# Reworking the token-id scatter: ready-made token ids per image, two slot buffers, a split scatter on GpSimd, and reordered VectorE and Sync work

A Trainium2 kernel in raw Bass, reviewed for correctness before it was run.

## The reference

~~~python
import numpy as np
import jax
import jax.numpy as jnp
def _softmax(x, axis=-1):
    return jax.nn.softmax(x, axis=axis)
def _gelu(x):
    return jax.nn.gelu(x, approximate=True)
def _silu(x):
    return jax.nn.silu(x)
def _sigmoid(x):
    return jax.nn.sigmoid(x)
def _layernorm(x, axis=-1, eps=1e-05):
    m = jnp.mean(x, axis=axis, keepdims=True)
    v = jnp.var(x, axis=axis, keepdims=True)
    return (x - m) / jnp.sqrt(v + eps)
def _scatter_add(tgt, idx, src, axis=0):
    return tgt.at[idx].add(src)
def _segment_sum(src, seg, n):
    return jax.ops.segment_sum(src, seg, n)
kernel_name = 'mk_conv_attn_hybrid_d2_conv_nchw256_r2_dcbaa4'
def setup_inputs(seed: int=0):
    np.random.seed(seed)
    _w = jnp.asarray
    def _rec_inputs():
        import jax
        import jax.numpy as jnp
        _gk = jax.random.key(seed)
        x = -0.0002928 + 1 * jax.random.normal(jax.random.fold_in(_gk, 1), (4, 128, 32, 32), jnp.float32)
        return x
    x = _rec_inputs()
    def _L0_conv_setup():
        import jax, jax.numpy as jnp
        import numpy as np
        B, C, H, W = (4, 128, 32, 32)
        DQK = C // 8
        key = jax.random.key(seed)
        ks = jax.random.split(key, 8)
        std = 1.0 / np.sqrt(C)
        x = jax.random.normal(ks[0], (B, C, H, W), dtype=jnp.float32)
        Wq = jax.random.normal(ks[1], (DQK, C), dtype=jnp.float32) * std
        bq = jnp.zeros((DQK,), dtype=jnp.float32)
        Wk = jax.random.normal(ks[2], (DQK, C), dtype=jnp.float32) * std
        bk = jnp.zeros((DQK,), dtype=jnp.float32)
        Wv = jax.random.normal(ks[3], (C, C), dtype=jnp.float32) * std
        bv = jnp.zeros((C,), dtype=jnp.float32)
        gamma = jax.random.normal(ks[4], (1,), dtype=jnp.float32) * 0.1
        return {'x': x, 'Wq': Wq, 'bq': bq, 'Wk': Wk, 'bk': bk, 'Wv': Wv, 'bv': bv, 'gamma': gamma}
    _L0_conv_all = _L0_conv_setup()
    _L0_conv_in = {k: v for k, v in _L0_conv_all.items() if k in ('Wq', 'bq', 'Wk', 'bk', 'Wv', 'bv', 'gamma')}
    del _L0_conv_all
    def _L1_attn_setup():
        import jax, jax.numpy as jnp
        import numpy as np
        B, N, DIM, H, R = (8, 2048, 128, 8, 32)
        key = jax.random.key(seed)
        k0, k1, k2, k3 = jax.random.split(key, 4)
        x = jax.random.normal(k0, (B, N, DIM), jnp.float32)
        qkv_w = jax.random.normal(k1, (DIM, 2 * H * DIM), jnp.float32) * 0.02
        qkv_b = jnp.zeros((2 * H * DIM,), jnp.float32)
        lunchbox = jax.random.normal(k2, (DIM, R), jnp.float32) * (1.0 / np.sqrt(DIM))
        proj_w = jax.random.normal(k3, (H * DIM, DIM), jnp.float32) * 0.02
        proj_b = jnp.zeros((DIM,), jnp.float32)
        return dict(x=x, qkv_w=qkv_w, qkv_b=qkv_b, lunchbox=lunchbox, proj_w=proj_w, proj_b=proj_b)
    _L1_attn_all = _L1_attn_setup()
    _L1_attn_in = {k: v for k, v in _L1_attn_all.items() if k in ('qkv_w', 'qkv_b', 'lunchbox', 'proj_w', 'proj_b')}
    del _L1_attn_all
    def _L1_ffn_setup():
        import jax, jax.numpy as jnp
        import numpy as np
        N_EXPERTS = 8
        TOP_K = 2
        key = jax.random.key(seed)
        ks = jax.random.split(key, 5)
        B, T, C, E, H = (8, 1024, 128, 8, 341)
        scale = 1.0 / np.sqrt(C)
        return {'x': jax.random.normal(ks[0], (B, T, C), dtype=jnp.float32), 'router_w': jax.random.normal(ks[1], (E, C), dtype=jnp.float32) * scale, 'w1': jax.random.normal(ks[2], (E, H, C), dtype=jnp.float32) * scale, 'w2': jax.random.normal(ks[3], (E, C, H), dtype=jnp.float32) * (1.0 / np.sqrt(H)), 'w3': jax.random.normal(ks[4], (E, H, C), dtype=jnp.float32) * scale}
    _L1_ffn_all = _L1_ffn_setup()
    _L1_ffn_in = {k: v for k, v in _L1_ffn_all.items() if k in ('router_w', 'w1', 'w2', 'w3')}
    del _L1_ffn_all
    return {'x': x, 'L0_conv_Wq': _L0_conv_in['Wq'], 'L0_conv_bq': _L0_conv_in['bq'], 'L0_conv_Wk': _L0_conv_in['Wk'], 'L0_conv_bk': _L0_conv_in['bk'], 'L0_conv_Wv': _L0_conv_in['Wv'], 'L0_conv_bv': _L0_conv_in['bv'], 'L0_conv_gamma': _L0_conv_in['gamma'], 'L1_attn_qkv_w': _L1_attn_in['qkv_w'], 'L1_attn_qkv_b': _L1_attn_in['qkv_b'], 'L1_attn_lunchbox': _L1_attn_in['lunchbox'], 'L1_attn_proj_w': _L1_attn_in['proj_w'], 'L1_attn_proj_b': _L1_attn_in['proj_b'], 'L1_ffn_router_w': _L1_ffn_in['router_w'], 'L1_ffn_w1': _L1_ffn_in['w1'], 'L1_ffn_w2': _L1_ffn_in['w2'], 'L1_ffn_w3': _L1_ffn_in['w3']}
def reference(x, L0_conv_Wq, L0_conv_bq, L0_conv_Wk, L0_conv_bk, L0_conv_Wv, L0_conv_bv, L0_conv_gamma, L1_attn_qkv_w, L1_attn_qkv_b, L1_attn_lunchbox, L1_attn_proj_w, L1_attn_proj_b, L1_ffn_router_w, L1_ffn_w1, L1_ffn_w2, L1_ffn_w3):
    import jax
    import jax.numpy as jnp
    def _L0_conv_ref(x, Wq, bq, Wk, bk, Wv, bv, gamma):
        import jax, jax.numpy as jnp
        import numpy as np
        B, C, H, W = (4, 128, 32, 32)
        DQK = C // 8
        b, c, h, w = x.shape
        n = h * w
        xf = x.reshape(b, c, n)
        q = jnp.einsum('oc,bcn->bno', Wq, xf) + bq
        k = jnp.einsum('oc,bcn->bon', Wk, xf) + bk[:, None]
        v = jnp.einsum('oc,bcn->bon', Wv, xf) + bv[:, None]
        scale = jnp.sqrt(jnp.asarray(DQK, dtype=x.dtype))
        attn = jax.nn.softmax(jnp.einsum('bnd,bdm->bnm', q, k) / scale, axis=-1)
        out = jnp.einsum('bcm,bnm->bcn', v, attn)
        out = out.reshape(b, c, h, w)
        return gamma[0] * out + x
    def _L1_attn_ref(x, qkv_w, qkv_b, lunchbox, proj_w, proj_b):
        import jax, jax.numpy as jnp
        import numpy as np
        B, N, DIM, H, R = (8, 2048, 128, 8, 32)
        Bsz, Nseq, C = x.shape
        D, Rr = lunchbox.shape
        Hh = qkv_w.shape[1] // (2 * D)
        scale = max(D, Rr) ** (-0.5)
        h = x @ qkv_w + qkv_b
        h = jnp.transpose(h, (0, 2, 1)).reshape(Bsz, 2, Hh, D, Nseq)
        q, v = (h[:, 0], h[:, 1])
        attn = jnp.einsum('bhdn,dr->bhrd', q, lunchbox) * scale
        res = jnp.einsum('bhrd,bhdn->bhnd', attn, v)
        out = res.reshape(Bsz, Nseq, Hh * D) @ proj_w + proj_b
        return out
    def _L1_ffn_ref(x, router_w, w1, w2, w3):
        import jax, jax.numpy as jnp
        import numpy as np
        N_EXPERTS = 8
        TOP_K = 2
        B, T, C = x.shape
        flat = x.reshape(-1, C)
        logits = flat @ router_w.T
        probs = jax.nn.softmax(logits, axis=-1)
        topk_probs, topk_idx = jax.lax.top_k(probs, TOP_K)
        topk_probs = topk_probs / (jnp.sum(topk_probs, axis=-1, keepdims=True) + 1e-09)
        onehot = jax.nn.one_hot(topk_idx, N_EXPERTS, dtype=flat.dtype)
        gates = jnp.einsum('nk,nke->ne', topk_probs, onehot)
        h1 = jnp.einsum('nc,ehc->neh', flat, w1)
        h3 = jnp.einsum('nc,ehc->neh', flat, w3)
        h = jax.nn.silu(h1) * h3
        y = jnp.einsum('neh,ech->nec', h, w2)
        out = jnp.einsum('ne,nec->nc', gates, y)
        return out.reshape(B, T, C)
    def _gn(v, G=32, eps=1e-05):
        B_, C_, H_, W_ = v.shape
        g = v.reshape(B_, G, C_ // G, H_, W_)
        m = jnp.mean(g, axis=(2, 3, 4), keepdims=True)
        s = jnp.var(g, axis=(2, 3, 4), keepdims=True)
        return ((g - m) / jnp.sqrt(s + eps)).reshape(v.shape)
    def _ln_c(v, eps=1e-06):
        m = jnp.mean(v, axis=1, keepdims=True)
        s = jnp.var(v, axis=1, keepdims=True)
        return (v - m) / jnp.sqrt(s + eps)
    def _ln_t(v, eps=1e-05):
        m = jnp.mean(v, axis=-1, keepdims=True)
        s = jnp.var(v, axis=-1, keepdims=True)
        return (v - m) / jnp.sqrt(s + eps)
    def _to_tokens(v):
        B_, C_, H_, W_ = v.shape
        return v.reshape(B_, C_, H_ * W_).transpose(0, 2, 1)
    def _from_tokens(t, like):
        B_, C_, H_, W_ = like.shape
        return t.transpose(0, 2, 1).reshape(B_, C_, H_, W_)
    x = _L0_conv_ref(x, L0_conv_Wq, L0_conv_bq, L0_conv_Wk, L0_conv_bk, L0_conv_Wv, L0_conv_bv, L0_conv_gamma)
    t = _to_tokens(x)
    t = t + _L1_attn_ref(_ln_t(t), L1_attn_qkv_w, L1_attn_qkv_b, L1_attn_lunchbox, L1_attn_proj_w, L1_attn_proj_b)
    t = t + _L1_ffn_ref(_ln_t(t), L1_ffn_router_w, L1_ffn_w1, L1_ffn_w2, L1_ffn_w3)
    x = _from_tokens(t, x)
    return x
_drawn_inputs = setup_inputs
def setup_inputs(seed=0):
    import zlib
    import numpy as np
    out = dict(_drawn_inputs(seed))
    spreads = {'L0_conv_bq': (0.0, 1.247),
     'L0_conv_bk': (0.0, 2.0),
     'L0_conv_bv': (0.0, 0.1),
     'L1_attn_qkv_b': (0.0, 0.1),
     'L1_attn_proj_b': (0.0, 0.1)}
    factors = {}
    for name, (base, spread) in spreads.items():
        noise = np.random.default_rng([zlib.crc32(name.encode()), seed]).standard_normal(out[name].shape)
        drawn = base * np.exp(spread * noise) if base else spread * noise
        out[name] = jnp.asarray(drawn.astype(out[name].dtype))
    for name, factor in factors.items():
        out[name] = (out[name] * factor).astype(out[name].dtype)
    return out
~~~

## The kernel before

This version passed the check below.

Parts that the change does not touch are left out, as marked.

~~~python
from contextlib import ExitStack
import concourse.bass as bass
from concourse import mybir
ALU = mybir.AluOpType
ACT = mybir.ActivationFunctionType
AX_X = mybir.AxisListType.X
F32 = mybir.dt.float32
F32R = mybir.dt.float32r
BF16 = mybir.dt.bfloat16
I32 = mybir.dt.int32
P = 128
C_IDENT = 0
C_LOW = 128
C_RANK = 129
C_BASE = 137
C_TILE = 145
FFN_MAX = 72
C_ROW = C_TILE + FFN_MAX
C_DIGIT = C_ROW + 1
C_IOTA = C_DIGIT + FFN_MAX
C_HIGH = C_IOTA + P
C_COLS = C_HIGH + 16
# ... lines 23 to 33 left out
def conv_attn_moe_kernel(nc, x, cst, tri, tokid, pad_ids, wqk, bqk, wvT, bvB, gammaB, wq, bq, lunch, wvD, bvD, wp, bpB,
                         routerT, w13, w2T, out):
    IMAGES, C, N = x.shape
    TILES = N // P
    TOKENS = IMAGES * N
    DQK = 16
    STACK = 4 * DQK
    HEADS = wp.shape[1]
    EXPERTS = routerT.shape[1]
    HID2 = w13.shape[2]
    HID = HID2 // 2
    CHUNK = -(-HID // 3)
    REGION = TOKENS
    FFN_TILES = 2 * TOKENS // P + EXPERTS
    assert FFN_TILES == FFN_MAX
    RESULTS = 2 * TOKENS + 2 * EXPERTS * P
    HALVES = 2 * IMAGES
    SLOTS8 = 8
    GROUPS = FFN_TILES // SLOTS8
    assert GROUPS % 2 == 1
    AHEAD = 6
    H13 = 170
    W_A = HID2 // 2 + 1
    SLOTS = pad_ids.shape[0] * pad_ids.shape[1]
    HALF = N // 2
    VCOLS = C + 1
    RING = 4
    PAIRS = HEADS // 2
    ids_dram = nc.dram_tensor("ids_dram", [SLOTS, 1], I32, kind="Internal").ap()
    ln2_dram = nc.dram_tensor("ln2_dram", [TOKENS, C], F32, kind="Internal").ap()
    y_dram = nc.dram_tensor("y_dram", [RESULTS, C], F32, kind="Internal").ap()
    with ExitStack() as ctx:
        def sb(name, shape, dt=F32):
            return ctx.enter_context(nc.sbuf_tensor(name + "_sb", shape, dt))
        def psum(name, shape):
            return ctx.enter_context(nc.psum_tensor(name, shape, F32))
        def sem(name):
            return ctx.enter_context(nc.semaphore(name))
        cst_s = sb("cst_s", [P, C_COLS])
        tri_s = sb("tri_s", [P, 2 * P], BF16)
        wqk_s = sb("wqk_s", [P, P])
        wvT_s = sb("wvT_s", [P, C])
        vec_s = sb("vec_s", [P, 2])
        bvB_s = sb("bvB_s", [P, C])
        wq_s = sb("wq_s", [P, HEADS * P])
        bq_s = sb("bq_s", [P, HEADS])
# ... lines 80 to 126 left out
        g_bv = sb("g_bv", [P, HEADS])
        bp_col = sb("bp_col", [P, 1])
        out_bias = sb("out_bias", [P, HEADS])
        wp_sum = sb("wp_sum", [P, C])
        t2 = sb("t2", [P, IMAGES * TILES, C])
        wp_raw = t2[:, (IMAGES - 1) * TILES:IMAGES * TILES, :]
        ln2 = sb("ln2", [P, TILES, C])
        small = sb("small", [P, 8, TILES])
        logit = sb("logit", [P, TILES, EXPERTS])
        prob = sb("prob", [P, TILES, EXPERTS])
        tie = sb("tie", [P, TILES, EXPERTS])
        others = sb("others", [P, TILES, EXPERTS])
        lesser = sb("lesser", [P, TILES])
        second = sb("second", [P, TILES])
        pick = sb("pick", [P, 2, TILES, EXPERTS])
        both = sb("both", [P, TILES, EXPERTS], BF16)
        gates = sb("gates", [P, 2, IMAGES * TILES])
        base = sb("base", [P, EXPERTS])
        slots = sb("slots", [P, 2 * TILES], I32)
        tok = sb("tok", [P, 2 * TILES], I32)
        counts_before = sb("counts_before", [P, EXPERTS])
        counts = sb("counts", [P, EXPERTS])
        packed = sb("packed", [P, EXPERTS])
        last_place = sb("last_place", [P, 2, 2 * TILES])
        last_int = sb("last_int", [P, 2, 2 * TILES], I32)
        ids_f = sb("ids_f", [P, FFN_TILES])
        counts_i = sb("counts_i", [P, EXPERTS], I32)
        n_tiles = sb("n_tiles", [P, EXPERTS])
        some_ends, more_ends, ends = (sb(name, [P, EXPERTS]) for name in ("some_ends", "more_ends", "ends"))
        past = sb("past", [1, FFN_TILES, EXPERTS])
        ended = sb("ended", [P, EXPERTS])
        tile_at = sb("tile_at", [P, 3])
        tile_row = sb("tile_row", [P, 1], I32)
        expert_f = sb("expert_f", [1, FFN_TILES])
        word_f = sb("word_f", [1, GROUPS])
        words = sb("words", [1, 1 + GROUPS], I32)
        table = sb("table", [1, GROUPS], I32)
        ids_rows = sb("ids_rows", [FFN_TILES, P], I32)
        ids_rows_f = sb("ids_rows_f", [FFN_TILES, P])
        ids = sb("ids", [P, FFN_TILES], I32)
        id_slot = sb("id_slot", [P, SLOTS8], I32)
        tok_slot = sb("tok_slot", [P, SLOTS8], I32)
        x_hi = [sb(f"x_hi{b}", [P, P], F32R) for b in range(2)]
        x_lo = [sb(f"x_lo{b}", [P, P], F32R) for b in range(2)]
# ... lines 171 to 188 left out
        bank_c = [psum(f"bank_c{h}", [P, 512]) for h in range(2)]
        loaded = {n: sem(f"{n}_loaded") for n in ("cst", "wqk", "wv", "attn", "router", "w2", "tok")}
        x_loaded, w13_loaded, w13_parts = sem("x_loaded"), sem("w13_loaded"), sem("w13_parts")
        ids_cleared = sem("ids_cleared")
        consts_made, pool_made = sem("consts_made"), sem("pool_made")
        K = TILES // 2
        def order_a(h):
# ... lines 196 to 198 left out
            for i in range(IMAGES + 1):
                order += [("turned", i - 1, 0)] * (i > 0) + [("qk", i + 1, 0)] * (i + 1 < IMAGES)
                order += [("ln2", i - 1, 0)] * (i > 0) + [("route", i - 1, 0)] * (i > 0 and h == 0)
                if i + 1 < IMAGES:
                    order += [("xt", i + 1, 0), ("v", i + 1, 0)] + scores(i + 1, range(TILES)) + [("rows", i + 1, 0)]
            return order
        def order_s(b):
            order = [("scores", 0, m) for m in range(K)]
            for i in range(IMAGES + 1):
                order += [("rank", i - 1, 0)] * (i > 0 and b == 0)
                if i < IMAGES:
                    order += [("vh", i, k) for k in range(HEADS // 2)]
# ... lines 211 to 216 left out
        A = [Uses(sem(f"a_filled{h}"), sem(f"a_drained{h}"), order_a(h)) for h in range(2)]
        S = [Uses(sem(f"s_filled{b}"), sem(f"s_drained{b}"), order_s(b)) for b in range(2)]
        Cb = [Uses(sem(f"c_filled{b}"), sem(f"c_drained{b}"), order_c(b)) for b in range(2)]
        stack_step, max_step = sem("stack_step"), sem("max_step")
        norm_step, gate_step = sem("norm_step"), sem("gate_step")
        rstd_ready, exp_ready = sem("rstd_ready"), sem("exp_ready")
        ln2_stored, ids_stored = sem("ln2_stored"), sem("ids_stored")
        STACK_STEPS, MAX_STEPS, NORM_STEPS, GATE_STEPS = 2, 4, 16, 23
        LN1_STEP, SECOND_STEP, BOTH_STEP, SLOT_STEP = 8, 6, 11, 15
        LN2_STEP = (12, 16)
        setup, den_ready, tok_step = sem("setup"), sem("den_ready"), sem("tok_step")
        heads_made, vh_high, lnT_high, lnT_low = sem("heads_made"), sem("vh_high"), sem("lnT_high"), sem("lnT_low")
        wv_turned, wv_high, g_step, bias_ready = sem("wv_turned"), sem("wv_high"), sem("g_step"), sem("bias_ready")
        G_STEPS = 3
        MAX_BESIDE = [[], [], [], [3], [], [4], [5], [6, 7]]
# ... lines 232 to 244 left out
        out_kept, out_stored = sem("out_kept"), sem("out_stored")
        def experts_loop(eng, tile, begin=lambda group, groups: None):
            def body(first, groups):
                for j in range(groups * SLOTS8):
                    tile(first + j, j % SLOTS8, j)
            begin(0, 1)
            body(0, 1)
# ... lines 252 to 259 left out
        def gathered_value(t, k):
            return (t - k) * (16 // SLOTS8) + 16
        scattered_value = gathered_value
        ident = cst_s[:, C_IDENT:C_IDENT + P]
        block = ctx.enter_context(nc.Block())
        @block.sync
        def _(sp):
            sp.dma_start(xc[:], x[0]).then_inc(x_loaded, 16)
            sp.dma_start(wqk_s[:], wqk).then_inc(loaded["wqk"], 16)
            sp.dma_start(vec_s[:, 0:1], bqk).then_inc(loaded["wqk"], 16)
            sp.dma_start(vec_s[:, 1:2], gammaB).then_inc(loaded["wqk"], 16)
            sp.dma_start(cst_s[:], cst).then_inc(loaded["cst"], 16)
            sp.dma_start(tri_s[:], tri).then_inc(loaded["cst"], 16)
            sp.dma_start(wvT_s[:], wvT).then_inc(loaded["wv"], 16)
            sp.dma_start(bvB_s[:], bvB).then_inc(loaded["wv"], 16)
            for dst, src in ((wq_s, wq), (bq_s, bq), (lunch_s, lunch), (wvD_s, wvD), (bvD_s, bvD), (wp_raw, wp), (bpB_s, bpB)):
                sp.dma_start(dst if dst is wp_raw else dst[:], src).then_inc(loaded["attn"], 16)
            sp.dma_start(routerT_s[:], routerT).then_inc(loaded["router"], 16)
            sp.dma_start(tok[:], tokid).then_inc(loaded["tok"], 16)
            sp.dma_start(ids_dram.rearrange("(a b) c -> a (b c)", b=pad_ids.shape[1]), pad_ids).then_inc(ids_cleared, 16)
            def store_ln2(i):
                sp.wait_ge(norm_step, i * NORM_STEPS + NORM_STEPS)
                sp.dma_start(ln2_dram[bass.ds(i * N, N), :].rearrange("(n p) c -> p n c", p=P), ln2[:]).then_inc(ln2_stored, 16)
            def load_x(i):
                sp.wait_ge(A[1].filled, A[1].full(i - 1, "v"))
                sp.dma_start(xc[:], x[bass.ds(i, 1)].rearrange("i c n -> c (i n)")).then_inc(x_loaded, 16)
            load_x(1)
            for i in range(IMAGES - 2):
                store_ln2(i)
                load_x(i + 2)
            store_ln2(IMAGES - 2)
            for c in Cb:
                sp.wait_ge(c.filled, c.full(IMAGES - 1, "pv", K - 1))
            sp.dma_start(w13_raw, w13.rearrange("p e h -> p (e h)")).then_inc(w13_loaded, 16)
            for c in Cb:
                sp.wait_ge(c.filled, c.full(IMAGES - 1, "attn"))
            for k in range(3):
                sp.dma_start(w2_s[k], w2T[:, k]).then_inc(loaded["w2"], 16)
            store_ln2(IMAGES - 1)
            sp.wait_ge(ln2_stored, 16 * IMAGES + 16)
            for k in range(SLOTS8):
                sp.wait_ge(scattered[k], 16 * GROUPS)
            for h in range(HALVES):
                for k in range(2):
                    rows = y_dram[k * TOKENS + h * HALF:k * TOKENS + (h + 1) * HALF, :]
                    sp.dma_start(y_in[:, h, k], rows.rearrange("(n p) c -> p n c", p=P)).then_inc(y_loaded[h], 16)
            for h in range(HALVES):
                sp.wait_ge(out_kept, h + 1)
                sp.dma_start(out[h // 2, :, h % 2 * HALF:(h % 2 + 1) * HALF], y_out[h]).then_inc(out_stored, 16)
            sp.wait_ge(out_stored, 16 * HALVES)
        @block.tensor
        def _(pe):
# ... lines 312 to 332 left out
            def scores_by_query(i, n):
                if n == 0:
                    pe.wait_ge(stack_step, i * STACK_STEPS + (STACK_STEPS + 1))
                for h in range(2):
                    pe.wait_ge(A[h].drained, A[h].before(i, "scores", n))
# ... lines 338 to 374 left out
            def turn_wv():
                pe.wait_ge(loaded["attn"], 16 * 7)
                for h in range(2):
                    for j in range(4):
# ... lines 379 to 381 left out
            def head_sums(i):
# ... lines 383 to 386 left out
                last.then_inc(Cb[0].filled, 1)
            def head_values(i, hd):
                s = S[hd % 2]
                pe.wait_ge(s.drained, s.before(i, "vh", hd // 2))
                if hd == 0:
                    pe.wait_ge(lnT_high, 2 * i + 2)
# ... lines 393 to 399 left out
            def biases(i):
                pe.wait_ge(g_step, i * G_STEPS + G_STEPS)
                pe.wait_ge(Cb[1].drained, Cb[1].before(i, "bias"))
                mm(bank_c[1][:, 0:HEADS], wp_sum[:], g_bv[:]).then_inc(Cb[1].filled, 1)
            def project_heads(i, pair, ks):
                h, r = pair // 2, pair % 2
                if ks.start == 0:
# ... lines 407 to 436 left out
            def rank(i):
                pe.wait_ge(gate_step, i * GATE_STEPS + BOTH_STEP)
                pe.wait_ge(S[0].drained, S[0].before(i, "rank"))
                W = TILES * EXPERTS
# ... lines 441 to 446 left out
                last.then_inc(S[0].filled, 1)
            def image(i, first=False, last=False):
                for n in range(TILES):
                    weigh_values(i, n)
# ... lines 451 to 495 left out
                if last:
                    turn_out(i, 1)
            pe.wait_ge(loaded["wqk"], 48)
            project_qk(0)
            pe.wait_ge(loaded["cst"], 32)
            project_xt(0)
            pe.wait_ge(loaded["wv"], 32)
            project_v(0)
            pe.wait_ge(consts_made, 4)
# ... lines 505 to 509 left out
            for m in range(TILES):
                scores_by_key(0, m)
            pe.wait_ge(loaded["router"], 16)
            pe.wait_ge(heads_made, 7)
            image(0, first=True)
# ... lines 515 to 571 left out
            pe.wait_ge(w13_low, 2)
            pe.wait_ge(loaded["w2"], 48)
            turn_x(0, 0)
            turn_x(1, 1)
# ... lines 576 to 589 left out
        def _(act):
            def stack_sums(i):
                for h in range(2):
                    act.wait_ge(A[h].filled, A[h].full(i, "qk"))
                    act.wait_ge(stack_step, i * STACK_STEPS + 1)
                    nc.scalar.activation(qk_hi[:, h * HALF:(h + 1) * HALF], bank_a[h][:, :], ACT.Identity, bias=vec_s[:, 0:1])
                    nc.scalar.activation(qk_sum[:, h * HALF:(h + 1) * HALF], bank_a[h][:, :], ACT.Identity,
# ... lines 597 to 631 left out
            def keep_head_values(i):
                act.wait_ge(g_step, i * G_STEPS + 2)
                for hd in range(HEADS):
                    s = S[hd % 2]
                    act.wait_ge(s.filled, s.full(i, "vh", hd // 2))
                    nc.scalar.activation(vh_hi[:, hd % RING, :], bank_s[hd % 2][:, :], ACT.Copy, scale=g_head[:, hd:hd + 1]).then_inc(vh_high, 1)
            def keep_ln2T(i, h):
                act.wait_ge(A[h].filled, A[h].full(i, "ln2"))
                nc.scalar.copy(lnT[:, h * HALF:(h + 1) * HALF], bank_a[h][:, :]).then_inc(A[h].drained, 1)
            def gate_exps(i):
                act.wait_ge(gate_step, i * GATE_STEPS + SECOND_STEP)
                nc.scalar.activation(prob[:].rearrange("p n e -> p (n e)"), logit[:].rearrange("p n e -> p (n e)"), ACT.Exp)
                nc.scalar.activation(second[:], lesser[:], ACT.Exp).then_inc(exp_ready, 1)
            def image(i, first=False, last=False):
                if not last:
                    stack_sums(i + 1)
# ... lines 648 to 705 left out
        def _(dve):
            V = nc.vector
            def step(ins, s, start, n):
                ins.then_inc(s, 1)
                dve.wait_ge(s, start + n)
            def bcast_e(ap):
                return ap.unsqueeze(2).broadcast_to([P, TILES, EXPERTS])
            def make_stacks(i):
                for h in range(2):
                    dve.wait_ge(A[h].drained, A[h].after(i, "qk"))
                for k, (dst, lo) in enumerate(((q_stack, 0), (k_stack, STACK))):
                    rows = slice(lo, lo + STACK)
                    V.scalar_tensor_tensor(out=dst[0:STACK, :], in0=qk_hi[rows, :].bitcast(F32), scalar=cst_s[rows, C_LOW:C_LOW + 1],
                                           in1=qk_sum[rows, :], op0=ALU.mult, op1=ALU.add).then_inc(stack_step, 1)
            def keep_v(i):
                for h in range(2):
# ... lines 722 to 737 left out
            def attended(i, n):
# ... lines 739 to 743 left out
                V.scalar_tensor_tensor(out=t1[:, n, :], in0=bank_c[n % 2][:, 0:C], scalar=rden[:, n:n + 1],
                                       in1=xt2[:, i % 2, n, :], op0=ALU.mult, op1=ALU.add).then_inc(c.drained, 1)
            def norm_vars(i, tiles, first, eps):
                dve.wait_ge(norm_step, i * NORM_STEPS + (first + 1))
                for n in range(tiles.start, tiles.stop):
                    last = V.bn_aggr(mean_var[:, n, :], stats[:, n, :])
                step(last, norm_step, i * NORM_STEPS, first + 2)
                V.tensor_scalar(var_eps[:, tiles], mean_var[:, tiles, 1], eps, None, ALU.add).then_inc(norm_step, 1)
            def normalise(i, src, dst, tiles, which):
                dve.wait_ge(rstd_ready, i * 4 + (which + 1))
                for n in range(tiles.start, tiles.stop):
                    last = V.tensor_scalar(dst[:, n, :], src(n), mean_var[:, n, 0:1], rstd[:, n:n + 1], ALU.subtract, ALU.mult)
# ... lines 756 to 770 left out
            def low_lnT(i):
                for h in range(2):
                    dve.wait_ge(lnT_high, 2 * i + h + 1)
                    V.tensor_tensor(by_stride(lnT_lo, h), bank_c[h][:, :].rearrange("c (p k) -> c p k", k=HEADS),
                                    by_stride(lnT_hi, h).bitcast(F32), ALU.subtract).then_inc(lnT_low, 1)
            def low_head_values(i, hd):
                s = S[hd % 2]
                dve.wait_ge(vh_high, i * HEADS + (hd + 1))
                V.scalar_tensor_tensor(out=vh_lo[:, hd % RING, :], in0=bank_s[hd % 2][:, :], scalar=g_head[:, hd:hd + 1],
                                       in1=vh_hi[:, hd % RING, :].bitcast(F32), op0=ALU.mult, op1=ALU.subtract).then_inc(s.drained, 1)
            def keep_bias(i):
                dve.wait_ge(Cb[1].filled, Cb[1].full(i, "bias"))
                V.tensor_scalar(out_bias[:], bank_c[1][:, 0:HEADS], bp_col[:, 0:1], None, ALU.add).then_inc(Cb[1].drained, 1)
            def keep_outT(i, h):
                if h == 0:
# ... lines 786 to 789 left out
            def linear_attended(i, h):
# ... lines 791 to 798 left out
                norm_vars(i, slice(4 * h, 4 * h + 4), 8 + 4 * h, 1e-5)
            def norm2(i, h):
                if h == 0:
                    dve.wait_ge(ln2_stored, 16 * i + 16)
                normalise(i, lambda n: t2[:, i * TILES + n, :], ln2, slice(4 * h, 4 * h + 4), 2 + h)
            mx, z, wmax, den = (small[:, k, :] for k in range(4))
# ... lines 805 to 834 left out
            def set_gates(i):
                at = gate_chain(i, SLOT_STEP)
                g = [gates[:, k, bass.ds(i * TILES, TILES)] for k in range(2)]
                at(V.tensor_reduce(z, prob[:], AX_X, ALU.add))
                at(V.reciprocal(z, z))
                at(V.tensor_tensor(second[:], second[:], z, ALU.mult))
                at(V.tensor_tensor(den, z, second[:], ALU.add))
                at(V.tensor_scalar(den, den, 1e-9, None, ALU.add))
                at(V.reciprocal(den, den))
                at(V.tensor_tensor(g[0], z, den, ALU.mult))
                at(V.tensor_tensor(g[1], second[:], den, ALU.mult))
            def keep_ranks(i):
                at = gate_chain(i, BOTH_STEP)
                W = TILES * EXPERTS
                dve.wait_ge(exp_ready, i + 1)
                dve.wait_ge(S[0].filled, S[0].full(i, "rank"))
                at(V.tensor_tensor(logit[:], bank_s[0][:, 0:W].rearrange("p (n e) -> p n e", e=EXPERTS),
                                   base[:].unsqueeze(1).broadcast_to([P, TILES, EXPERTS]), ALU.add))
                V.tensor_tensor(base[:], bank_s[0][:, W:W + EXPERTS], base[:], ALU.add).then_inc(S[0].drained, 1)
            def set_slots(i):
                at = gate_chain(i, BOTH_STEP + 1)
                at(V.tensor_tensor(pick[:], pick[:], logit[:].unsqueeze(1).broadcast_to([P, 2, TILES, EXPERTS]), ALU.mult))
                slot_f = small[:, 6:8, :].rearrange("p k n -> p (k n)")
                at(V.tensor_reduce(slot_f, pick[:].rearrange("p k n e -> p (k n) e"), AX_X, ALU.add))
                dve.wait_ge(tok_step, i + 1)
                at(V.tensor_copy(slots[:], slot_f))
            def image(i, first=False, last=False):
                half_a, half_b, t1_tile = slice(0, 4), slice(4, 8), lambda n: t1[:, n, :]
                for n in range(TILES):
                    attended(i, n)
                    if n >= 1:
                        t1_stats(i, n - 1)
                    if n == 0 and not first:
                        linear_attended(i - 1, 1)
                    if n == 1 and not first:
                        norm2(i - 1, 1)
                    if n == 2 and not last:
                        make_stacks(i + 1)
                    if n == 4:
                        norm_vars(i, half_a, 0, 1e-5)
                        if not first:
                            shift_logits(i - 1)
                    if n == 5:
                        normalise(i, t1_tile, ln1, half_a, 0)
                    if n == 6 and not first:
                        pick_first(i - 1)
                    if n == 7 and not last:
                        keep_v(i + 1)
                t1_stats(i, TILES - 1)
                norm_vars(i, half_b, 4, 1e-5)
                if not first:
                    pick_second(i - 1)
                if not last:
                    row_max(i + 1, 0)
                normalise(i, t1_tile, ln1, half_b, 1)
                if not last:
                    row_max(i + 1, 1)
                if not first:
                    keep_ranks(i - 1)
                low_lnT(i)
                if not last:
                    row_max(i + 1, 2)
                head_weights(i)
                low_head_values(i, 0)
                low_head_values(i, 1)
                for hd in range(2, HEADS):
                    if not last:
                        for n in MAX_BESIDE[hd]:
                            row_max(i + 1, n)
                    if hd == 3:
                        keep_bias(i)
                    low_head_values(i, hd)
                    if hd == 3 and not first:
                        set_slots(i - 1)
                if not last:
                    negate_max(i + 1)
                keep_outT(i, 0)
                linear_attended(i, 0)
                norm2(i, 0)
                if not first and not last:
                    set_gates(i - 1)
                keep_outT(i, 1)
            V.memset(max_cols[:], 0.0).then_inc(consts_made, 1)
            V.memset(v_ext[:, :, :, C:VCOLS], 1.0).then_inc(consts_made, 1)
            V.memset(k_stack[STACK:STACK + 2, :].bitcast(F32), 1.0).then_inc(consts_made, 1)
            for bank in (*A, *S, *Cb):
                dve.sem_inc(bank.drained, 1)
            for s, by in ((stack_step, 1), (tok_step, 1), (ln2_stored, 16)):
                dve.sem_inc(s, by)
            dve.wait_ge(loaded["wqk"], 48)
            dve.wait_ge(loaded["cst"], 32)
            dve.wait_ge(loaded["wv"], 32)
            V.tensor_scalar(gbv[:], bvB_s[:], vec_s[:, 1:2], None, ALU.mult).then_inc(consts_made, 1)
            dve.wait_ge(consts_made, 4)
            make_stacks(0)
            keep_v(0)
            for n in range(TILES):
                row_max(0, n)
            negate_max(0)
            dve.wait_ge(loaded["attn"], 16 * 7)
            V.tensor_scalar(nbq[:], bq_s[:], float(N), None, ALU.mult).then_inc(heads_made, 1)
            V.tensor_reduce(lunch_sum[:], lunch_s[:], AX_X, ALU.add).then_inc(setup, 1)
            V.tensor_copy(base[:], cst_s[:, C_BASE:C_BASE + EXPERTS]).then_inc(setup, 1)
            dve.wait_ge(setup, 2)
            V.tensor_scalar(lunch_sum[:], lunch_sum[:], float(max(P, lunch.shape[1])) ** -0.5, None, ALU.mult).then_inc(heads_made, 1)
            V.tensor_reduce(wp_sum[:], wp_raw.rearrange("p k c -> p c k"), AX_X, ALU.add).then_inc(heads_made, 1)
            V.tensor_copy(wp_hi[:], wp_raw).then_inc(heads_made, 1)
# ... lines 942 to 944 left out
            for h in range(2):
                V.tensor_tensor(wv_lo[:, h * HALF:(h + 1) * HALF], bank_c[h][:, :], wv_hi[:, h * HALF:(h + 1) * HALF].bitcast(F32), ALU.subtract).then_inc(heads_made, 1)
            image(0, first=True)
            for i in range(1, IMAGES - 1):
                image(i)
            image(IMAGES - 1, last=True)
            linear_attended(IMAGES - 1, 1)
            norm2(IMAGES - 1, 1)
            set_gates(IMAGES - 2)
            shift_logits(IMAGES - 1)
            pick_first(IMAGES - 1)
            pick_second(IMAGES - 1)
            def ready_token(t, k):
                V.tensor_scalar(tok_slot[:, k:k + 1], ids[:, bass.ds(t, 1)], TOKENS - 1, None, ALU.bitwise_and).then_inc(slot_ready, 1)
            def ready_result(t, k):
                if not isinstance(t, int) or t >= SLOTS8:
                    dve.wait_ge(scattered[k], scattered_value(t, k) - 16)
                V.tensor_scalar(id_slot[:, k:k + 1], ids[:, bass.ds(t, 1)], 0, None, ALU.bitwise_or)
            marks = [0]
            def then(ins):
# ... lines 965 to 967 left out
            W = TILES * EXPERTS
            dve.wait_ge(S[0].filled, S[0].full(IMAGES - 1, "rank"))
            then(V.tensor_tensor(counts[:], bank_s[0][:, W:W + EXPERTS], counts_before[:], ALU.add))
            then(V.tensor_scalar(counts_i[:], counts[:], float(P - 1), None, ALU.add))
            then(V.tensor_scalar(counts_i[:], counts_i[:], P.bit_length() - 1, None, ALU.arith_shift_right))
            then(V.tensor_copy(n_tiles[:], counts_i[:]))
            sums, far = [n_tiles, some_ends, more_ends, ends], 1
# ... lines 975 to 979 left out
            expert, before, row = (tile_at[:, k:k + 1] for k in range(3))
            then(V.tensor_scalar(ended[:], ends[:], at_row, None, ALU.is_le))
            then(V.tensor_reduce(expert, ended[:], AX_X, ALU.add))
            then(V.tensor_tensor(ended[:], ended[:], n_tiles[:], ALU.mult))
            then(V.tensor_reduce(before, ended[:], AX_X, ALU.add))
            then(V.tensor_tensor(row, at_row, before, ALU.subtract))
            then(V.scalar_tensor_tensor(out=row, in0=expert, scalar=float(REGION // P), in1=row, op0=ALU.mult, op1=ALU.add))
            V.tensor_copy(tile_row[:], row).then_inc(rows_ready, 1)
            then(V.tensor_tensor(packed[:], ends[:], n_tiles[:], ALU.subtract))
# ... lines 989 to 1011 left out
            F = FFN_TILES
            then(V.tensor_scalar(ids_f[:], bank_c[0][:, 0:F], -1.0, 1.0, ALU.mult, ALU.add))
            then(V.tensor_tensor(ids_f[:], ids_f[:], bank_c[1][:, 0:F], ALU.mult))
            then(V.tensor_tensor(ids_f[:], ids_f[:], bank_c[0][:, F:2 * F], ALU.add))
            V.scalar_tensor_tensor(out=ids[:], in0=bank_c[0][:, 2 * F:3 * F], scalar=float(P), in1=ids_f[:], op0=ALU.mult, op1=ALU.add).then_inc(ids_ready, 1)
            dve.wait_ge(ids_ready, 1)
            for t in range(AHEAD + 1):
# ... lines 1019 to 1023 left out
            then(V.tensor_reduce(expert_f[:], past[:], AX_X, ALU.add))
            then(V.scalar_tensor_tensor(out=expert_f[:], in0=expert_f[:], scalar=float(EXPERTS - 1), in1=cst_s[0:1, C_DIGIT:C_DIGIT + FFN_TILES],
                                        op0=ALU.min, op1=ALU.mult))
            then(V.memset(words[:, 0:1], 0))
            then(V.tensor_reduce(word_f[:], expert_f[:].rearrange("p (g k) -> p g k", k=SLOTS8), AX_X, ALU.add))
            then(V.tensor_copy(words[:, 1:1 + GROUPS], word_f[:]))
            bits = (EXPERTS - 1).bit_length()
            then(V.tensor_scalar(table[:], words[:, 0:GROUPS], bits * (SLOTS8 - 2), None, ALU.logical_shift_right))
            then(V.tensor_scalar(words[:, 1:1 + GROUPS], words[:, 1:1 + GROUPS], 2 * bits, None, ALU.logical_shift_left))
            then(V.tensor_tensor(table[:], table[:], words[:, 1:1 + GROUPS], ALU.bitwise_or))
            dve.wait_ge(w13_low, 2)
# ... lines 1035 to 1067 left out
                last.then_inc(y_added, 1)
            def keep_out(h):
                dve.wait_ge(y_turned, h + 1)
                V.tensor_copy(y_out[h], bank_a[h % 2][:, :]).then_inc(out_kept, 1)
            for h in range(HALVES):
                add_first(h)
                if h >= 1:
                    keep_out(h - 1)
            keep_out(HALVES - 1)
        @block.gpsimd
        def _(pool):
            G = nc.gpsimd
            G.memset(minus_half[:], -0.5).then_inc(pool_made, 1)
            pool.wait_ge(pool_made, 1)
            def rstds(i, which):
                tiles, step_ready = slice(4 * (which % 2), 4 * (which % 2) + 4), (3, 7, 11, 15)[which]
                pool.wait_ge(norm_step, i * NORM_STEPS + step_ready)
                G.tensor_tensor(rstd[:, tiles], var_eps[:, tiles], minus_half[:, tiles], ALU.pow).then_inc(rstd_ready, 1)
            def scatter_ids(i):
                pool.wait_ge(gate_step, i * GATE_STEPS + SLOT_STEP)
                for k in range(2 * TILES):
                    G.indirect_dma_start(ids_dram, bass.IndirectOffsetOnAxis(ap=slots[:, k:k + 1], axis=0),
                                         tok[:, k:k + 1], None).then_inc(ids_stored, 16)
                pool.wait_ge(ids_stored, 16 * 2 * TILES * (i + 1))
                G.tensor_scalar(tok[:], tok[:], float(N), None, ALU.add).then_inc(tok_step, 1)
                pool.wait_ge(tok_step, i + 2)
            pool.wait_ge(ids_cleared, 16)
            pool.wait_ge(loaded["attn"], 16 * 7)
            pool.wait_ge(loaded["tok"], 16)
            def image(i, first=False):
                for which in range(2):
                    rstds(i, which)
                if not first:
                    scatter_ids(i - 1)
                for which in range(2, 4):
                    rstds(i, which)
            image(0, first=True)
            for i in range(1, IMAGES):
                image(i)
            for k, part in enumerate((slice(0, 4 * HID2), slice(4 * HID2, W13))):
                pool.wait_ge(w13_parts, k + 1)
                G.tensor_tensor(w13_lo[:, part], w13_raw[:, part], w13_hi[:, part].bitcast(F32), ALU.subtract).then_inc(w13_low, 1)
            def gather(t, k):
                if not isinstance(t, int) or t >= SLOTS8:
                    pool.wait_ge(x_turned, t - (SLOTS8 - 1))
                pool.wait_ge(slot_ready, t + 1)
                G.indirect_dma_start(x_rows[k], None, ln2_dram, bass.IndirectOffsetOnAxis(ap=tok_slot[:, k:k + 1], axis=0)).then_inc(gathered[k], 16)
            def scatter(t, k):
                pool.wait_ge(y_kept, t + 1)
                G.indirect_dma_start(y_dram, bass.IndirectOffsetOnAxis(ap=id_slot[:, k:k + 1], axis=0), y_rows[k], None).then_inc(scattered[k], 16)
            def tile(t, k, j):
                if not isinstance(t, int) or t + AHEAD < FFN_TILES:
                    gather(t + AHEAD, (k + AHEAD) % SLOTS8)
                scatter(t, k)
            pool.wait_ge(ids_stored, 16 * 2 * TILES * (IMAGES - 1))
            pool.wait_ge(ln2_stored, 16 * IMAGES + 16)
            pool.wait_ge(rows_ready, 1)
            G.indirect_dma_start(ids_rows[:], None, ids_dram.rearrange("(a b) c -> a (b c)", b=P),
                                 bass.IndirectOffsetOnAxis(ap=tile_row[0:FFN_TILES, :], axis=0)).then_inc(ids_loaded, 16)
            pool.wait_ge(w13_low, 2)
            for t in range(AHEAD):
                gather(t, t)
            experts_loop(pool, tile)
def host_layout(np, ml, d):
    f = {k: np.ascontiguousarray(np.asarray(v)) for k, v in d.items()}
# ... lines 1133 to 1146 left out
    tri = np.concatenate([np.triu(np.ones((P, P)), 1), np.ones((P, P))], 1).astype(ml.bfloat16)
    tok = np.arange(2)[:, None, None] * tokens + np.arange(tiles)[None, :, None] * P + np.arange(P)[None, None, :]
    tok = tok.reshape(2 * tiles, P).T.astype(np.int32)
    cst = np.concatenate([ident, low, np.tile(experts - e, (P, 1)), np.tile(e * tokens, (P, 1)), np.tile(np.arange(FFN_MAX), (P, 1)),
                          np.arange(P)[:, None], np.tile(float(experts) ** (np.arange(FFN_MAX) % 8), (P, 1)),
                          np.tile(np.arange(P), (P, 1)), np.tile(tok[0] // P + (images - 1) * n // P, (P, 1))], 1).astype(np.float32)
    rows = np.arange(P)
    pad = [np.tile(2 * tokens + P * k + rows, tokens // P) for k in range(experts)]
# ... lines 1155 to 1161 left out
    return {
        "x": f["x"].reshape(images, c, n), "cst": cst, "tri": tri, "tokid": tok, "pad_ids": pad,
        "wqk": np.concatenate([f["L0_conv_Wq"].T] * 4 + [f["L0_conv_Wk"].T] * 4, 1),
        "bqk": np.concatenate([f["L0_conv_bq"]] * 4 + [f["L0_conv_bk"]] * 4)[:, None],
        "wvT": f["L0_conv_Wv"].T, "bvB": np.tile(f["L0_conv_bv"], (P, 1)), "gammaB": np.tile(f["L0_conv_gamma"], (P, 1)),
        "wq": w[:, :heads * dim], "bq": bq.reshape(heads, dim).T, "lunch": f["L1_attn_lunchbox"],
# ... lines 1168 to 1170 left out
        "bpB": np.tile(f["L1_attn_proj_b"], (P, 1)), "routerT": f["L1_ffn_router_w"].T,
# ... lines 1172 to 1174 left out
_ORDER = ["x", "cst", "tri", "tokid", "pad_ids", "wqk", "bqk", "wvT", "bvB", "gammaB", "wq", "bq", "lunch", "wvD", "bvD", "wp",
          "bpB", "routerT", "w13", "w2T"]
def kernel(**inputs):
# ... lines 1178 to 1184 left out
    for name in _ORDER:
        a = np.ascontiguousarray(layout[name])
        arrays[f"in_{name}_dram"] = a
        args.append(nc.dram_tensor(f"in_{name}_dram", a.shape, mybir.dt.from_np(a.dtype), kind="ExternalInput").ap())
    shape = inputs["x"].shape
    flat = (shape[0], shape[1], shape[2] * shape[3])
    args.append(nc.dram_tensor("out_0_dram", flat, F32, kind="ExternalOutput").ap())
# ... lines 1192 to 1195 left out
~~~

## The change

The change takes the id scatter's round trips off the critical path. Token ids for the first three images are made once in `tok[:, i, :]`, and slot numbers alternate between the two halves of `slots2`, so GpSimd need not drain each image's sixteen scatters before moving on. The scatters are issued twelve and four around `rstds(i, 2)`, and `set_slots` runs earlier to feed them sooner. The next image is loaded ahead of the layer-norm store, and `norm2(i, 0)` moves behind `keep_outT(i, 1)` so that VectorE does not stall on the reciprocal root.

~~~diff
--- before.py
+++ after.py
@@ -57,8 +57,9 @@
     SLOTS = pad_ids.shape[0] * pad_ids.shape[1]
     HALF = N // 2
     VCOLS = C + 1
     RING = 4
+    SCATTERS_FIRST = 12
     PAIRS = HEADS // 2
     ids_dram = nc.dram_tensor("ids_dram", [SLOTS, 1], I32, kind="Internal").ap()
     ln2_dram = nc.dram_tensor("ln2_dram", [TOKENS, C], F32, kind="Internal").ap()
     y_dram = nc.dram_tensor("y_dram", [RESULTS, C], F32, kind="Internal").ap()
@@ -141,10 +142,10 @@
         pick = sb("pick", [P, 2, TILES, EXPERTS])
         both = sb("both", [P, TILES, EXPERTS], BF16)
         gates = sb("gates", [P, 2, IMAGES * TILES])
         base = sb("base", [P, EXPERTS])
-        slots = sb("slots", [P, 2 * TILES], I32)
-        tok = sb("tok", [P, 2 * TILES], I32)
+        tok = sb("tok", [P, IMAGES - 1, 2 * TILES], I32)
+        slots2 = sb("slots2", [P, 2, 2 * TILES], I32)
         counts_before = sb("counts_before", [P, EXPERTS])
         counts = sb("counts", [P, EXPERTS])
         packed = sb("packed", [P, EXPERTS])
         last_place = sb("last_place", [P, 2, 2 * TILES])
@@ -274,9 +275,9 @@
             sp.dma_start(bvB_s[:], bvB).then_inc(loaded["wv"], 16)
             for dst, src in ((wq_s, wq), (bq_s, bq), (lunch_s, lunch), (wvD_s, wvD), (bvD_s, bvD), (wp_raw, wp), (bpB_s, bpB)):
                 sp.dma_start(dst if dst is wp_raw else dst[:], src).then_inc(loaded["attn"], 16)
             sp.dma_start(routerT_s[:], routerT).then_inc(loaded["router"], 16)
-            sp.dma_start(tok[:], tokid).then_inc(loaded["tok"], 16)
+            sp.dma_start(tok[:, 0, :], tokid).then_inc(loaded["tok"], 16)
             sp.dma_start(ids_dram.rearrange("(a b) c -> a (b c)", b=pad_ids.shape[1]), pad_ids).then_inc(ids_cleared, 16)
             def store_ln2(i):
                 sp.wait_ge(norm_step, i * NORM_STEPS + NORM_STEPS)
                 sp.dma_start(ln2_dram[bass.ds(i * N, N), :].rearrange("(n p) c -> p n c", p=P), ln2[:]).then_inc(ln2_stored, 16)
@@ -284,10 +285,10 @@
                 sp.wait_ge(A[1].filled, A[1].full(i - 1, "v"))
                 sp.dma_start(xc[:], x[bass.ds(i, 1)].rearrange("i c n -> c (i n)")).then_inc(x_loaded, 16)
             load_x(1)
             for i in range(IMAGES - 2):
+                load_x(i + 2)
                 store_ln2(i)
-                load_x(i + 2)
             store_ln2(IMAGES - 2)
             for c in Cb:
                 sp.wait_ge(c.filled, c.full(IMAGES - 1, "pv", K - 1))
             sp.dma_start(w13_raw, w13.rearrange("p e h -> p (e h)")).then_inc(w13_loaded, 16)
@@ -855,10 +856,11 @@
                 at = gate_chain(i, BOTH_STEP + 1)
                 at(V.tensor_tensor(pick[:], pick[:], logit[:].unsqueeze(1).broadcast_to([P, 2, TILES, EXPERTS]), ALU.mult))
                 slot_f = small[:, 6:8, :].rearrange("p k n -> p (k n)")
                 at(V.tensor_reduce(slot_f, pick[:].rearrange("p k n e -> p (k n) e"), AX_X, ALU.add))
-                dve.wait_ge(tok_step, i + 1)
-                at(V.tensor_copy(slots[:], slot_f))
+                if i >= 2:
+                    dve.wait_ge(ids_stored, 16 * 2 * TILES * (i - 1))
+                at(V.tensor_copy(slots2[:, i % 2, :], slot_f))
             def image(i, first=False, last=False):
                 half_a, half_b, t1_tile = slice(0, 4), slice(4, 8), lambda n: t1[:, n, :]
                 for n in range(TILES):
                     attended(i, n)
@@ -891,8 +893,10 @@
                     row_max(i + 1, 1)
                 if not first:
                     keep_ranks(i - 1)
                 low_lnT(i)
+                if not first:
+                    set_slots(i - 1)
                 if not last:
                     row_max(i + 1, 2)
                 head_weights(i)
                 low_head_values(i, 0)
@@ -903,24 +907,22 @@
                             row_max(i + 1, n)
                     if hd == 3:
                         keep_bias(i)
                     low_head_values(i, hd)
-                    if hd == 3 and not first:
-                        set_slots(i - 1)
                 if not last:
                     negate_max(i + 1)
                 keep_outT(i, 0)
                 linear_attended(i, 0)
-                norm2(i, 0)
                 if not first and not last:
                     set_gates(i - 1)
                 keep_outT(i, 1)
+                norm2(i, 0)
             V.memset(max_cols[:], 0.0).then_inc(consts_made, 1)
             V.memset(v_ext[:, :, :, C:VCOLS], 1.0).then_inc(consts_made, 1)
             V.memset(k_stack[STACK:STACK + 2, :].bitcast(F32), 1.0).then_inc(consts_made, 1)
             for bank in (*A, *S, *Cb):
                 dve.sem_inc(bank.drained, 1)
-            for s, by in ((stack_step, 1), (tok_step, 1), (ln2_stored, 16)):
+            for s, by in ((stack_step, 1), (ln2_stored, 16)):
                 dve.sem_inc(s, by)
             dve.wait_ge(loaded["wqk"], 48)
             dve.wait_ge(loaded["cst"], 32)
             dve.wait_ge(loaded["wv"], 32)
@@ -1082,26 +1084,28 @@
             def rstds(i, which):
                 tiles, step_ready = slice(4 * (which % 2), 4 * (which % 2) + 4), (3, 7, 11, 15)[which]
                 pool.wait_ge(norm_step, i * NORM_STEPS + step_ready)
                 G.tensor_tensor(rstd[:, tiles], var_eps[:, tiles], minus_half[:, tiles], ALU.pow).then_inc(rstd_ready, 1)
-            def scatter_ids(i):
+            def scatter_ids(i, ks):
                 pool.wait_ge(gate_step, i * GATE_STEPS + SLOT_STEP)
-                for k in range(2 * TILES):
-                    G.indirect_dma_start(ids_dram, bass.IndirectOffsetOnAxis(ap=slots[:, k:k + 1], axis=0),
-                                         tok[:, k:k + 1], None).then_inc(ids_stored, 16)
-                pool.wait_ge(ids_stored, 16 * 2 * TILES * (i + 1))
-                G.tensor_scalar(tok[:], tok[:], float(N), None, ALU.add).then_inc(tok_step, 1)
-                pool.wait_ge(tok_step, i + 2)
+                for k in ks:
+                    G.indirect_dma_start(ids_dram, bass.IndirectOffsetOnAxis(ap=slots2[:, i % 2, k:k + 1], axis=0),
+                                         tok[:, i, k:k + 1], None).then_inc(ids_stored, 16)
             pool.wait_ge(ids_cleared, 16)
             pool.wait_ge(loaded["attn"], 16 * 7)
             pool.wait_ge(loaded["tok"], 16)
+            for i in range(1, IMAGES - 1):
+                G.tensor_scalar(tok[:, i, :], tok[:, 0, :], float(i * N), None, ALU.add).then_inc(tok_step, 1)
+            pool.wait_ge(tok_step, IMAGES - 2)
             def image(i, first=False):
                 for which in range(2):
                     rstds(i, which)
                 if not first:
-                    scatter_ids(i - 1)
-                for which in range(2, 4):
-                    rstds(i, which)
+                    scatter_ids(i - 1, range(SCATTERS_FIRST))
+                rstds(i, 2)
+                if not first:
+                    scatter_ids(i - 1, range(SCATTERS_FIRST, 2 * TILES))
+                rstds(i, 3)
             image(0, first=True)
             for i in range(1, IMAGES):
                 image(i)
             for k, part in enumerate((slice(0, 4 * HID2), slice(4 * HID2, W13))):
~~~

## The check

The check is the build for the chip, then a run in the instruction-level simulator with its race detector on. The run must end, and the outputs must be finite and agree with the reference within bounds. The ways it can end:

A. it passes
B. a data race: two accesses to the same memory (SBUF, PSUM or DRAM) that nothing orders, a PSUM bank conflict among them
C. a semaphore race: a wait that different increments can meet, or an increment or clear that is not ordered with a wait and can change what the wait sees
D. deadlock or hang: instructions wait on each other for ever, whether the build finds the cycle, the simulator stops, or the run times out
E. NaN or inf turns up in an output or on the way
F. wrong values: finite, but they differ from the reference by more than the check allows
G. a read of memory that was never written or still holds another tile's data, or an access out of bounds
H. the build refuses the kernel: no space, an operand or instruction that the hardware rules do not allow, or a check of the builder such as low-precision accumulation
I. the chip stops the program with an error

## The review, before the run

Numbers used: IMAGES = 4, TILES = 8, sixteen scatters per image, each adding 16 to `ids_stored`, so 256 per image.

**Slot buffer reuse (least trusted).** `set_slots(i)` writes `slots2[:, i % 2, :]`, and the scatters of image i read it as their offsets.
- Images 0 and 1 use fresh halves.
- `set_slots(2)`, run in VectorE's `image(3)`, overwrites the half read by image 0's scatters. Its only guard is `dve.wait_ge(ids_stored, 16 * 2 * TILES * (i - 1))`, which is 256.
- The old `scatter_ids` ended with `pool.wait_ge(ids_stored, 16 * 2 * TILES * (i + 1))`, so only one image's scatters were ever in flight. That wait is gone.
- GpSimd now issues image 1's scatters in its `image(2)` after waiting only on `gate_step`. That wait is met by `set_slots(1)`, which skips the `ids_stored` wait because i < 2.
- Nothing therefore orders image 1's 256 increments after image 0's completions, nor after VectorE's wait. Up to 512 can arrive, and 256 may be a mixture: 240 from image 0 and 16 from image 1, with one of image 0's scatters unfinished.

The Trainium skill's DMA page says transfers in flight on a shared semaphore can fill each other's count, and that queue order is not completion order. The rest of the kernel respects this: `gathered[k]`, `scattered[k]` and `y_loaded[h]` are separate semaphores, and `loaded[...]` waits take full totals. A detector that does not assume ordered DMA completion will refuse this wait. If it treats the GpSimd queue as ordered, the wait passes.

**Final `ids_stored` wait.** It asks for 768, the exact total, so the later gather from `ids_dram` is safe.

**Scatter against scatter in `ids_dram`.** Two images may now overlap. Slots are distinct per token, and sixteen unordered scatters already coexisted before.

**Token ids.** `tok[:, 0, :]` is loaded before use. Two adds fill rows 1 and 2, and `pool.wait_ge(tok_step, IMAGES - 2)` waits for both. The dropped initial `tok_step` increment matches the removed VectorE wait. Scatters use i = 0..2, within bounds.

**Gate chain.** `keep_ranks` reaches step 12, `set_slots` 13 to 15, and `set_gates` 16 to 23. Moving `set_slots` leaves this order intact. `logit` is complete through the chained wait, and ScalarE's read of it is closed by `exp_ready`.

**Norm chain.** `linear_attended(i, 0)` ends at 11, the moved `norm2(i, 0)` gives 12, and `linear_attended(i, 1)` in the next image continues to 15. `norm2` still waits on `ln2_stored` and `rstd_ready`. The bank order places the `ln2` transposes of image i in PE's next image, so `keep_outT(i, 1)` should not need step 12.

**Sync order.** `load_x(2)` waits for image 1's `v`, produced during PE's `image(0)`. `store_ln2(0)` becomes ready only in VectorE's `image(1)`. `load_x(3)` needs `v` of image 2, from PE's `image(1)`, and `store_ln2(1)` follows later. No cycle appears, and the wait guarding `xc` is unchanged.

**GpSimd order.** The first twelve scatters need `set_slots(i-1)`, which precedes `linear_attended(i, 0)` on VectorE. `rstds(i, 2)` needs step 11, and the last four need nothing new. `set_slots(2)` waits on scatters issued two images earlier. No deadlock.

**Shapes and numerics.** `slots2[:, i % 2, k:k + 1]` and `tok[:, i, k:k + 1]` remain `[P, 1]` int32 operands. Values match the old running addition.

Chances: A 0.25, B 0.07, C 0.60, D 0.03, E 0.00, F 0.02, G 0.01, H 0.02, I 0.00.

Forecast: C

## The result

The version failed with a semaphore race.

~~~text
SemaphoreRace: DVE (I-8085) waits for semaphore $132 ids_stored >= 256, which can be met by Pool (I-9164) (incremented it to 16), Pool (I-9167) (incremented it to 32), Pool (I-9170) (incremented it to 48), Pool (I-9173) (incremented it to 64), Pool (I-9176) (incremented it to 80), Pool (I-9179) (incremented it to 96), Pool (I-9182) (incremented it to 112), Pool (I-9185) (incremented it to 128), Pool (I-9188) (incremented it to 144), Pool (I-9191) (incremented it to 160), Pool (I-9194) (incremented it to 176), Pool (I-9197) (incremented it to 192), Pool (I-9203) (incremented it to 208), Pool (I-9206) (incremented it to 224), Pool (I-9209) (incremented it to 240), Pool (I-9212) (incremented it to 256) and also by Pool (I-9222) (incremented it to 272), Pool (I-9225) (incremented it to 288), Pool (I-9228) (incremented it to 304), Pool (I-9231) (incremented it to 320), Pool (I-9234) (incremented it to 336), Pool (I-9237) (incremented it to 352), Pool (I-9240) (incremented it to 368), Pool (I-9243) (incremented it to 384), Pool (I-9246) (incremented it to 400), Pool (I-9249) (incremented it to 416), Pool (I-9252) (incremented it to 432), Pool (I-9255) (incremented it to 448), Pool (I-9261) (incremented it to 464), Pool (I-9264) (incremented it to 480), Pool (I-9267) (incremented it to  [cut]
~~~

## The repair

A later version passed the same check. Against the failing version:

~~~diff
--- before.py
+++ after.py
@@ -138,19 +138,19 @@
         tie = sb("tie", [P, TILES, EXPERTS])
         others = sb("others", [P, TILES, EXPERTS])
         lesser = sb("lesser", [P, TILES])
         second = sb("second", [P, TILES])
         pick = sb("pick", [P, 2, TILES, EXPERTS])
         both = sb("both", [P, TILES, EXPERTS], BF16)
         gates = sb("gates", [P, 2, IMAGES * TILES])
         base = sb("base", [P, EXPERTS])
         tok = sb("tok", [P, IMAGES - 1, 2 * TILES], I32)
-        slots2 = sb("slots2", [P, 2, 2 * TILES], I32)
+        slots = sb("slots", [P, IMAGES - 1, 2 * TILES], I32)
         counts_before = sb("counts_before", [P, EXPERTS])
         counts = sb("counts", [P, EXPERTS])
         packed = sb("packed", [P, EXPERTS])
         last_place = sb("last_place", [P, 2, 2 * TILES])
         last_int = sb("last_int", [P, 2, 2 * TILES], I32)
         ids_f = sb("ids_f", [P, FFN_TILES])
         counts_i = sb("counts_i", [P, EXPERTS], I32)
         n_tiles = sb("n_tiles", [P, EXPERTS])
         some_ends, more_ends, ends = (sb(name, [P, EXPERTS]) for name in ("some_ends", "more_ends", "ends"))
@@ -851,21 +851,19 @@
                 dve.wait_ge(S[0].filled, S[0].full(i, "rank"))
                 at(V.tensor_tensor(logit[:], bank_s[0][:, 0:W].rearrange("p (n e) -> p n e", e=EXPERTS),
                                    base[:].unsqueeze(1).broadcast_to([P, TILES, EXPERTS]), ALU.add))
                 V.tensor_tensor(base[:], bank_s[0][:, W:W + EXPERTS], base[:], ALU.add).then_inc(S[0].drained, 1)
             def set_slots(i):
                 at = gate_chain(i, BOTH_STEP + 1)
                 at(V.tensor_tensor(pick[:], pick[:], logit[:].unsqueeze(1).broadcast_to([P, 2, TILES, EXPERTS]), ALU.mult))
                 slot_f = small[:, 6:8, :].rearrange("p k n -> p (k n)")
                 at(V.tensor_reduce(slot_f, pick[:].rearrange("p k n e -> p (k n) e"), AX_X, ALU.add))
-                if i >= 2:
-                    dve.wait_ge(ids_stored, 16 * 2 * TILES * (i - 1))
-                at(V.tensor_copy(slots2[:, i % 2, :], slot_f))
+                at(V.tensor_copy(slots[:, i, :], slot_f))
             def image(i, first=False, last=False):
                 half_a, half_b, t1_tile = slice(0, 4), slice(4, 8), lambda n: t1[:, n, :]
                 for n in range(TILES):
                     attended(i, n)
                     if n >= 1:
                         t1_stats(i, n - 1)
                     if n == 0 and not first:
                         linear_attended(i - 1, 1)
                     if n == 1 and not first:
@@ -1082,19 +1080,19 @@
             G.memset(minus_half[:], -0.5).then_inc(pool_made, 1)
             pool.wait_ge(pool_made, 1)
             def rstds(i, which):
                 tiles, step_ready = slice(4 * (which % 2), 4 * (which % 2) + 4), (3, 7, 11, 15)[which]
                 pool.wait_ge(norm_step, i * NORM_STEPS + step_ready)
                 G.tensor_tensor(rstd[:, tiles], var_eps[:, tiles], minus_half[:, tiles], ALU.pow).then_inc(rstd_ready, 1)
             def scatter_ids(i, ks):
                 pool.wait_ge(gate_step, i * GATE_STEPS + SLOT_STEP)
                 for k in ks:
-                    G.indirect_dma_start(ids_dram, bass.IndirectOffsetOnAxis(ap=slots2[:, i % 2, k:k + 1], axis=0),
+                    G.indirect_dma_start(ids_dram, bass.IndirectOffsetOnAxis(ap=slots[:, i, k:k + 1], axis=0),
                                          tok[:, i, k:k + 1], None).then_inc(ids_stored, 16)
             pool.wait_ge(ids_cleared, 16)
             pool.wait_ge(loaded["attn"], 16 * 7)
             pool.wait_ge(loaded["tok"], 16)
             for i in range(1, IMAGES - 1):
                 G.tensor_scalar(tok[:, i, :], tok[:, 0, :], float(i * N), None, ALU.add).then_inc(tok_step, 1)
             pool.wait_ge(tok_step, IMAGES - 2)
             def image(i, first=False):
                 for which in range(2):
~~~

## Why

The fault is the wait that guards the reuse of a slot row. `set_slots` runs for i = 0, 1, 2, in VectorE's `image(1)`, `image(2)` and `image(3)`. The lines `if i >= 2:` and `dve.wait_ge(ids_stored, 16 * 2 * TILES * (i - 1))` therefore execute once, for i = 2, with the value 16 · 16 · 1 = 256. That is the message's `ids_stored >= 256`. The wait is meant to say that image 0's sixteen scatters are done, because `slots2[:, i % 2, :]` is about to overwrite the row they use as offsets.

Every scatter of every image adds 16 to the same `ids_stored`. The one wait inside `scatter_ids` for image 1 is for `gate_step` 1 · 23 + 15 = 38; the `rstds` calls in front of it wait for `norm_step`, which does not depend on `ids_stored` either. VectorE reaches that at the end of `set_slots(1)`, in its `image(2)`, one image before the wait. Nothing holds them back until image 0's scatters have completed, or until VectorE has passed the wait.

So 32 scatters, worth up to 512, may be counting when VectorE asks for 256. The count can be met while one of image 0's scatters is still short, with image 1 filling the gap.

The message's instruction numbers show the two images. Twelve numbers in steps of three, a gap and then four more carry the count from 16 to 256. This is `range(SCATTERS_FIRST)` and `range(SCATTERS_FIRST, 2 * TILES)` around `rstds(i, 2)`. The same pattern then starts again at 272, which is image 1. Image 2's scatters cannot join in: they need `gate_step` 2 · 23 + 15 = 61, which VectorE reaches only after this wait.

The old kernel put all images on one semaphore as well. It was safe because `scatter_ids` ended with `pool.wait_ge(ids_stored, 16 * 2 * TILES * (i + 1))`. That made each wait an exact total with nothing else in flight. The change removed that wait, and where VectorE had waited for `tok_step` it put a new partial-count wait on `ids_stored`.

The repair gives each of the three scattered images its own row, `slots = sb("slots", [P, IMAGES - 1, 2 * TILES], I32)`, and writes `slots[:, i, :]`. No row is written twice, so the wait has nothing left to guard and is deleted. The scatter's offset operand follows with `slots[:, i, k:k + 1]`. Deleting the wait alone would have left the overwrite unordered; the extra row is what makes the deletion sound, so this is a cure and not a silencing. The cost is 192 bytes per partition instead of 128.

The `ids_stored` wait that remains in the printed code is GpSimd's, for 16 · 16 · 3 = 768, the total of everything ever added. All printed hunks of the repair serve this one purpose.

The ready-made `tok` rows, the 12 and 4 split, the swapped `load_x` and `store_ln2` and the moved `norm2(i, 0)` all stay in the version that passed. They are not the cause.

The evidence does not settle whether the checker would also have reported a data race on `slots2`. A separate semaphore for each half of `slots2` should also have made the wait unambiguous (not run).

## On a chip

It could: the Trainium skill's DMA page reports, measured on trn2, that a wait can pass before an earlier transfer has landed when a later one in flight shares its semaphore, and here VectorE would then overwrite slot offsets belonging to an unfinished scatter. Whether ids would really go to wrong rows depends on when the scatter reads its offsets and on the nearly whole image of work between the two groups, and nothing shown settles either.

## The review in hindsight

The forecast was right, and the review named the line that failed. The deciding step was to ask what had kept the count honest before: "The old `scatter_ids` ended with `pool.wait_ge(ids_stored, 16 * 2 * TILES * (i + 1))`, so only one image's scatters were ever in flight. That wait is gone." It then showed that `set_slots(1)` skips the `ids_stored` wait, so image 1's scatters are free to run, and worked out the mixture of 240 and 16 that meets 256.

The one open fork, "If it treats the GpSimd queue as ordered, the wait passes", is decided by the message: increments issued later from the same queue are listed as able to meet the wait. Putting the final wait of 768 down as safe because it is the exact total was also right; the repaired version keeps it and passes.

## What to carry to other kernels

When a change lets more DMAs be in flight by removing a drain, recheck every wait on their semaphore. A wait for part of the total shows that particular transfers are done only if no later increment can arrive before all of theirs have, and sharing an issuing queue does not give that order. If the wait only protects a reused buffer, give each trip its own row and drop the wait where space allows. A wait for the full total of every increment the semaphore ever gets cannot be met with one of them missing.
